# A change to a kernel

A Trainium2 kernel in Tile for eight cores. Each change is traced through the code before it is run; then its result is given, and at the end why.

## The inputs

From the reference program:

~~~python
kernel_name = 'mk_conv_attn_hybrid_d2_conv_nchw512_r4_e19f9f'
~~~

The reference program's inputs, by name, type and shape, before any split over the cores:

~~~text
x: bfloat16 [16, 128, 16, 16]
L0_conv_Wq: bfloat16 [128, 128, 3, 3]
L0_conv_Wk: bfloat16 [128, 128, 3, 3]
L0_conv_Wv: bfloat16 [128, 128, 3, 3]
L0_conv_Wc: bfloat16 [128, 128, 3, 3]
L0_conv_gamma: bfloat16 [128]
L0_conv_beta: bfloat16 [128]
L1_attn_wq_s: bfloat16 [128, 128]
L1_attn_wk_s: bfloat16 [128, 128]
L1_attn_wv_r: bfloat16 [128, 32]
L1_attn_wq_r: bfloat16 [128, 128]
L1_attn_wk_ret: bfloat16 [16, 16]
L1_attn_w_out: bfloat16 [128, 128]
L1_ffn_Wg: bfloat16 [128, 8]
L1_ffn_W1: bfloat16 [8, 128, 512]
L1_ffn_W2: bfloat16 [8, 512, 128]
~~~

## The kernel

This version passes the check below. Parts that the changes do not touch are left out, as marked.

~~~python
import numpy as np
import ml_dtypes
from contextlib import ExitStack
from concourse import mybir
import concourse.bass as bass
from concourse.libnrt import PhysicalAddress, get_dma_mask_from_physical, logical_to_physical_core_id
BF = mybir.dt.bfloat16
F32 = mybir.dt.float32
U32 = mybir.dt.uint32
ACT = mybir.ActivationFunctionType
ALU = mybir.AluOpType
AX = mybir.AxisListType
# ... lines 13 to 18 stand in the diff
    p = np.arange(128)
    ident = np.eye(128)
    center = np.eye(128) - 1.0 / 128
    ones = np.full((128, 128), 1.0 / 128)
    maskneg = np.where((p[:, None] % 8) == (p[None, :] // 16), 0.0, -1e30)
    block = ((p[:, None] // 16) == (p[None, :] // 16)).astype(np.float64)
    rep = ((p[:, None] % 16) == (p[None, :] % 16)).astype(np.float64) * (p[:, None] < 16)
    c = np.concatenate([ident, center, ones, maskneg, block, rep], axis=1).astype(ml_dtypes.bfloat16)
    nl = (p // 8) % 2
    g = [(nl == n).astype(np.float32)[:, None] / (64 * 512) * np.ones((1, 128), np.float32) for n in range(2)]
    g.append(np.tile(np.arange(8, dtype=np.float32)[None], (128, 1)))
    g.append((p % 32 == 16).astype(np.float32)[:, None])
    return c, np.ascontiguousarray(np.concatenate(g, axis=1).astype(np.float32))
def kernel(tc, ins, outs):
    nc = tc.nc
    out = outs[0]
    x = ins["x"]
    cnp, gnp = _consts()
    cten = nc.inline_tensor(cnp, name="kconst_bf")
    gten = nc.inline_tensor(gnp, name="kconst_g")
    with ExitStack() as es:
        msched = es.enter_context(ExitStack())
        msched.enter_context(tc.manual_schedule())
        sb = es.enter_context(tc.sbuf_pool(name="sb", bufs=1))
        es0 = es.enter_context(ExitStack())
        ps0 = es0.enter_context(tc.psum_pool(name="ps0", bufs=8))
        warm = sb.tile([128, 512], BF, name="warm")
        nc.vector.memset(warm[:].bitcast(U32), 0)
        pid = nc.sync.partition_id()
        pidv = nc.vector.partition_id()
        pidp = nc.gpsimd.partition_id()
        def psP(shape, dt=F32):
            return ps0.tile(shape, dt, name="psP", tag="P", bufs=8)
        cst = sb.tile([128, 6, 128], BF, name="cst")
        xl = sb.tile([128, 16, 4, 16], BF, name="xl")
        wn = [sb.tile([128, 128, 9], BF, name=f"wn{i}") for i in range(4)]
        G = sb.tile([128, 265], F32, name="G")
        wsrc = [ins[w].rearrange("o i a b -> o (i a b)") for w in ("L0_conv_Wq", "L0_conv_Wk", "L0_conv_Wv", "L0_conv_Wc")]
        def wload(eng, i):
            eng.dma_start(out=wn[i][:].rearrange("p a b -> p (a b)"), in_=wsrc[i])
        nc.scalar.dma_start(out=cst[:].rearrange("p a b -> p (a b)")[:, 0:128], in_=cten[:, 0:128])
        wload(nc.scalar, 0)
        nc.scalar.preload_act_table_set("natural_log_exp_and_others")
        start = nc.s_assert_within(nc.sync.snap(2 * pid - 1 + (pid == 0) - (pid == 7)), 0, 12, skip_runtime_bounds_check_because=WHY)
        nc.sync.dma_start(out=xl[:], in_=x.rearrange("n c h w -> c n h w")[:, :, bass.ds(start, 4), :])
        wload(nc.sync, 1)
        wload(nc.sync, 2)
        nc.sync.dma_start(out=cst[:].rearrange("p a b -> p (a b)")[:, 128:768], in_=cten[:, 128:768])
        wqs = sb.tile([128, 8, 16], BF, name="wqs")
# ... lines 68 to 71 left out
        xo = sb.tile([128, 2, 256], BF, name="xo")
        nc.sync.dma_start(out=xo[:], in_=x.rearrange("n c h w -> c n (h w)")[:, bass.ds(2 * pid, 2), :])
        wqr = sb.tile([128, 128], BF, name="wqr")
        wvr = sb.tile([128, 32], BF, name="wvr")
        wout = sb.tile([128, 128], BF, name="wout")
        wkr = sb.tile([16, 16], BF, name="wkr")
        gb = sb.tile([128, 2], BF, name="gb")
        wg = sb.tile([128, 8], BF, name="wg")
        pn = sb.tile([128, 16, 6, 18], BF, name="pn")
        pv = sb.tile([128, 6, 18, 16], BF, name="pv")
        nc.vector.memset(pn[:].rearrange("p a b c -> p (a b c)").bitcast(U32), 0)
        nc.gpsimd.memset(pv[:].rearrange("p a b c -> p (a b c)").bitcast(U32), 0)
        eps5 = sb.tile([128, 1], F32, name="eps5")
        nc.vector.memset(eps5[:], 1e-5)
        nhalf = sb.tile([128, 2], F32, name="nhalf")
        nc.vector.memset(nhalf[:], -0.5)
        rv = nc.s_assert_within(nc.vector.snap(1 + (pidv == 0) - (pidv == 7)), 0, 2, skip_runtime_bounds_check_because=WHY)
        rp = nc.s_assert_within(nc.gpsimd.snap(1 + (pidp == 0) - (pidp == 7)), 0, 2, skip_runtime_bounds_check_because=WHY)
        imk = [[sb.tile([128, 18, 16], BF, name=f"im{b}{k}") for k in range(3)] for b in range(2)]
        ev = sb.tile([128, 16, 256], BF, name="ev")
        wqp = sb.tile([128, 8, 32], BF, name="wqp")
        wkp = sb.tile([128, 8, 32], BF, name="wkp")
        rva = [sb.tile([128, 2, 33], BF, name=f"rva{b}") for b in range(2)]
        wcat = sb.tile([128, 160], BF, name="wcat")
# ... lines 96 to 98 left out
        nc.gpsimd.dma_start(out=G[:], in_=gten[:, :])
        for b in range(2):
            for k in range(3):
                nc.gpsimd.memset(imk[b][k][:].rearrange("p b c -> p (b c)").bitcast(U32), 0)
# ... lines 103 to 105 left out
        nc.sync.dma_start(out=wout[:], in_=ins["L1_attn_w_out"][:, :])
        nc.sync.dma_start(out=wg[:], in_=ins["L1_ffn_Wg"][:, :])
        w1 = sb.tile([128, 8, 512], BF, name="w1")
        w2 = sb.tile([128, 8, 4, 128], BF, name="w2")
        for q in range(2):
            s = slice(4 * q, 4 * q + 4)
            nc.sync.dma_start(out=w1[:, s, :], in_=ins["L1_ffn_W1"].rearrange("e d f -> d e f")[:, s, :])
            nc.sync.dma_start(out=w2[:, s, :, :], in_=ins["L1_ffn_W2"].rearrange("e (p k) d -> p e k d", k=4)[:, s, :, :])
        nc.gpsimd.memset(wqp[:].rearrange("p a b -> p (a b)").bitcast(U32), 0)
        nc.gpsimd.memset(wkp[:].rearrange("p a b -> p (a b)").bitcast(U32), 0)
        for b in range(2):
            nc.gpsimd.memset(rva[b][:], 1.0)
        nc.gpsimd.tensor_copy(wcat[:, 128:144], wvr[:, 16:32])
        nc.gpsimd.tensor_tensor(wcat[:, 144:160], wvr[:, 0:16], wvr[:, 16:32], ALU.subtract)
        nc.gpsimd.tensor_copy(wqp[:, :, 0:16], wqs[:])
        nc.gpsimd.tensor_copy(wkp[:, :, 0:16], wks[:])
        nc.gpsimd.memset(ev[:].rearrange("p a b -> p (a b)").bitcast(U32), 0)
# ... lines 123 to 126 left out
        ones16 = G[:, 264:265]
        nm = sb.tile([128, 2, 4, 32], BF, name="nm")
        nc.gpsimd.memset(nm[:].rearrange("p a b c -> p (a b c)").bitcast(U32), 0)
        ident = cst[:, 0, :]
# ... lines 131 to 135 left out
        iota = G[:, 256:264]
        wpd = psP([128, 512])
        def dummy(n, m=512, pd=wpd):
            for _ in range(n):
                nc.tensor.matmul(pd[:, 0:m], warm[:, 0:128], warm[:, 0:m], start=True, stop=True)
        wt = [[sb.tile([128, 5 - z, 128], BF, name=f"wt{i}{z}") for z in range(2)] for i in range(4)]
        def tap(w, t):
            return w[t // 5][:, t % 5, :]
        def wtrans_pe(i):
            pts = [psP([128, 5 - z, 128], BF) for z in range(2)]
            for t in range(9):
                nc.tensor.transpose(pts[t // 5][:, t % 5, :], wn[i][:, :, t], ident)
# ... lines 148 to 154 left out
        def gram():
            pg = psP([128, 2, 128])
            for z, w in enumerate((wqs, wks)):
                nc.tensor.matmul(pg[:, z, :], w[:].rearrange("p a b -> p (a b)"), w[:].rearrange("p a b -> p (a b)"), start=True, stop=True)
            nc.vector.tensor_tensor(gk[:], pg[:], bmask.unsqueeze(1).to_broadcast([128, 2, 128]), ALU.mult)
        def conv_qk(i):
            p = psP([128, 16, 2, 16])
            for t in range(9):
                if i == 1 and t == 5:
                    gram()
                kh, kw = t // 3, t % 3
                nc.tensor.matmul(p[:], tap(wt[i], t), pn[:, :, 1 + kh:3 + kh, kw:kw + 16], start=(t == 0), stop=(t == 8))
# ... lines 167 to 169 left out
        nc.scalar.copy(wt[0][0][:], pt0[0][:])
        nc.vector.tensor_copy(wt[0][1][:], pt0[1][:])
        nc.vector.tensor_copy(pn[:, :, bass.ds(rv, 4), 1:17], xl[:])
        dummy(3)
        pq = conv_qk(0)
        pt1 = wtrans_pe(1)
        nc.scalar.copy(wt[1][0][:], pt1[0][:])
        nc.vector.tensor_copy(wt[1][1][:], pt1[1][:])
        pt2 = wtrans_pe(2)
        q_ = sb.tile([128, 4, 128], BF, name="q_")
        nc.scalar.activation(q_[:].rearrange("c a (n x) -> c a n x", x=8), pq.rearrange("c n (a x) -> c a n x", x=8), ACT.Copy, scale=float(1.0 / np.sqrt(128.0)))
        pk = conv_qk(1)
        nc.vector.tensor_copy(wt[2][1][:], pt2[1][:])
        nc.scalar.copy(wt[2][0][:], pt2[0][:])
        pg2 = psP([128, 2, 128])
# ... lines 185 to 188 left out
        nc.scalar.copy(k_[:].rearrange("c a (x n) -> c (a x) n", x=8), pk.rearrange("c n w -> c w n"))
        pvt = [psP([128, 2, 128]) for _ in range(2)]
        def conv_v(a):
            r, h = a // 2, a % 2
            for t in range(9):
                kh, kw = t // 3, t % 3
                nc.tensor.matmul(pvt[r][:, h, :], pv[:, 1 + r + kh, kw + 8 * h:kw + 8 * h + 8, :].rearrange("c w n -> c (w n)"), tap(wt[2], t), start=(t == 0), stop=(t == 8))
        conv_v(0)
        pS = [psP([128, 2, 128]) for _ in range(2)]
        for a in range(4):
            nc.tensor.matmul(pS[a // 2][:, a % 2, :], ident, mneg, start=True, stop=False)
# ... lines 200 to 202 left out
        pg3 = psP([128, 2, 128])
# ... lines 204 to 207 left out
        E = [sb.tile([128, 2, 128], BF, name=f"E{r}") for r in range(2)]
        ssum = [sb.tile([128, 2], F32, name=f"ssum{r}") for r in range(2)]
        rs = [sb.tile([128, 2], F32, name=f"rs{r}") for r in range(2)]
# ... lines 211 to 213 left out
        for r in range(2):
            nc.vector.tensor_reduce(nmax[r][:], pS[r][:], AX.X, ALU.max, negate=True)
        for r in range(2):
            for h in range(2):
                nc.scalar.activation(E[r][:, h, :], pS[r][:, h, :], ACT.Exp, bias=nmax[r][:, h:h + 1], accum_out=ssum[r][:, h:h + 1])
        nc.vector.tensor_copy(vt[0][:], pvt[0][:])
        gq = sb.tile([128, 128], F32, name="gq")
        nc.vector.tensor_copy(gq[:], pg3[:, 1])
        nc.vector.scalar_tensor_tensor(gr[:], pg3[:, 0], 1.0, gq[:], ALU.mult, ALU.mult, accum_out=gs[:])
        nc.vector.tensor_copy(vt[1][:], pvt[1][:])
        pK = psP([128, 16])
        nc.tensor.matmul(pK[:], rep, wkr[:], start=True, stop=True)
        pE = [psP([128, 2, 128], BF) for _ in range(2)]
        pV = [psP([128, 2, 128]) for _ in range(2)]
        for r in range(2):
            for h in range(2):
                nc.tensor.transpose(pE[r][:, h, :], E[r][:, h, :], ident)
        pg4 = psP([1, 128])
        nc.tensor.matmul(pg4[:], gs[:], bmf[:], start=True, stop=True)
        nc.vector.tensor_copy(ET[0][:], pE[0][:])
        nc.scalar.copy(ET[1][:], pE[1][:])
        for r in range(2):
            nc.vector.reciprocal(rs[r][:], ssum[r][:])
            for h in range(2):
                nc.tensor.matmul(pV[r][:, h, :], ET[r][:, h, :], vt[r][:, h, :], start=True, stop=True)
        nc.vector.tensor_tensor(a2a[:, 0:2], pV[0][:], rs[0][:].unsqueeze(2).to_broadcast([128, 2, 128]), ALU.mult)
        for h in range(2):
            nc.scalar.activation(a2a[:, 2 + h, :], pV[1][:, h, :], ACT.Copy, scale=rs[1][:, h:h + 1])
        y = sb.tile([128, 512], BF, name="y")
        with tc.collective(replica_groups=GROUPS, shared_outs=[y[:]], sems=1) as cc:
            (rsem,) = cc.sems
            inc = cc.remote_dma_broadcast_einops(y[:], a2a[:].rearrange("p a b -> p (a b)"), remote_sem=rsem, rearrange="R (S a) f -> S (R a) f")
            cc.wait_inc(rsem, inc, acquire=[y[:]])
        cc = es.enter_context(tc.collective(replica_groups=GROUPS, shared_outs=[ev[:]], sems=3))
        nc.vector.tensor_scalar(gl[:], pg4[:], 200.0, 0.0, ALU.is_lt, ALU.add, accum_out=gc[:])
        wkb = sb.tile([128, 8, 16], BF, name="wkb")
        nc.vector.tensor_tensor(wkb[:], bmask.rearrange("p (a b) -> p a b", a=8), pK[:].unsqueeze(1).to_broadcast([128, 8, 16]), ALU.mult)
        pt3 = wtrans_pe(3)
        nc.scalar.copy(wt[3][0][:], pt3[0][:])
        nc.scalar.copy(wt[3][1][:], pt3[1][:])
        pW = psP([128, 2, 128], BF)
        nc.tensor.transpose(pW[:, 0, :], wkb[:].rearrange("p a b -> p (a b)"), ident)
        nc.tensor.transpose(pW[:, 1, :], wqr[:], ident)
        wTT = sb.tile([128, 2, 128], BF, name="wTT")
        nc.vector.tensor_copy(wTT[:], pW[:])
        pU = psP([128, 128])
        nc.tensor.matmul(pU[:], wTT[:, 1, :], wTT[:, 0, :], start=True, stop=True)
        nc.scalar.copy(wcat[:, 0:128], pU[:])
        safe = nc.values_load(gc[0:1, 0:1].bitcast(mybir.dt.int32), min_val=0, max_val=COUNT, skip_runtime_bounds_check_because="it counts 128 comparisons")
        es0.close()
        msched.close()
        def rest(exact, es):
            msched = es.enter_context(ExitStack())
            msched.enter_context(tc.manual_schedule())
            sb = es.enter_context(tc.sbuf_pool(name="sb1", bufs=1))
            wk = es.enter_context(tc.sbuf_pool(name="wk", bufs=2))
# ... lines 270 to 293 stand in the diff
            rstd = sb.tile([128, 2], F32, name="rstd")
            nc.scalar.activation(rstd[:], var[:], ACT.Ln, bias=eps5[:], scale=-1.0)
            nc.scalar.activation(rstd[:], rstd[:], ACT.Exp, scale=-0.5)
            z_ = [sb.tile([128, 16, 16], F32, name=f"z{n}") for n in range(2)]
            nc.vector.tensor_scalar(z_[0][:].rearrange("c a b -> c (a b)"), pT[:, 0].rearrange("c R r h x -> c (R r h x)"), mm[:, 0, 0:1], None, ALU.subtract)
            sc = sb.tile([128, 2], F32, name="sc")
            nc.vector.tensor_scalar(sc[:], rstd[:], gbf[:, 0:1], None, ALU.mult)
            nc.vector.tensor_scalar(z_[1][:].rearrange("c a b -> c (a b)"), pT[:, 1].rearrange("c R r h x -> c (R r h x)"), mm[:, 1, 0:1], None, ALU.subtract)
            for n in range(2):
                nc.scalar.activation(imk[n][1][:, 1:17, :], z_[n][:], ACT.Relu, bias=gbf[:, 1:2], scale=sc[:, n:n + 1])
                nc.vector.tensor_copy(imk[n][0][:, 1:17, 1:16], imk[n][1][:, 1:17, 0:15])
                nc.vector.tensor_copy(imk[n][2][:, 1:17, 0:15], imk[n][1][:, 1:17, 1:16])
            t1 = [sb.tile([128, 128], F32, name=f"t1{v}") for v in range(4)]
            mv1 = [sb.tile([128, 2, 2], F32, name=f"mv1{b}") for b in range(2)]
            rst1 = [sb.tile([128, 2], F32, name=f"rst1{b}") for b in range(2)]
            nmr = [sb.tile([128, 1], F32, name=f"nmr{b}") for b in range(2)]
            xt1 = [sb.tile([128, 128], BF, name=f"xt1{v}") for v in range(4)]
            xn1 = [sb.tile([128, 256], BF, name=f"xn1{b}") for b in range(2)]
            sqt = [[sb.tile([128, 2, 128], BF, name=f"sq{b}{i}") for i in range(2)] for b in range(2)]
            skt = [sb.tile([128, 2, 256], BF, name=f"sk{b}") for b in range(2)]
            u = [sb.tile([128, 2, 8, 16], F32, name=f"u{b}") for b in range(2)]
# ... lines 315 to 350 stand in the diff
                else:
                    nc.vector.tensor_scalar(sqt[b][i][:], pq[:, :, i * 128:(i + 1) * 128], 0.25, None, ALU.mult)
            def k_ev(b, pk):
                nc.vector.tensor_copy(skt[b][:], pk[:])
            def guard(b):
                if exact:
                    nc.vector.tensor_scalar(skt[b][:], skt[b][:], ones16, None, ALU.add)
                    for i in range(2):
                        for p in range(2):
                            pm = psA([128, 2, 2, 256])
                            for g in range(2):
                                for k in range(2):
                                    o = 64 * p + 32 * k
                                    nc.tensor.matmul(pm[:, k, g, :], sqt[b][i][o:o + 16, g, :], skt[b][o:o + 16, g, :], start=True, stop=True)
                            nc.vector.tensor_reduce(nm[:, :, 2 * p:2 * p + 2, 16].rearrange("q g k -> q k g"), pm[:], AX.X, ALU.max, negate=True)
                        pn_ = psA([128, 2, 128], BF)
                        for g in range(2):
# ... lines 368 to 534 stand in the diff
                evb = ev[:].rearrange("p (m b) f -> p b m f", b=2)[:, b]
                rsem = cc.sems[z]
                for arm in tc.SwitchCoreId(engines=[mybir.EngineType.Pool], n=128):
                    me = arm.logical % 8
                    base = arm.logical - me
                    tgt = PhysicalAddress.from_phys(logical_to_physical_core_id(base), arm.pa.node_id)
                    if me != 0:
                        mask = get_dma_mask_from_physical(arm.pa.phys, tgt.phys)
                        cc.remote_dma(ev[:, 2 * me + b, ks], t3[b][:, ks], remote_sem=rsem, pid=tgt.pnc, routing_id=tgt.rid, dma_engine_mask=mask)
                    else:
                        tot = 0
                        for m in range(1, 8):
                            tot += bin(get_dma_mask_from_physical(logical_to_physical_core_id(base + m), tgt.phys)).count("1")
                        if z == 0:
                            cc.wait_entry_barrier(synchronizes=[ev[:]])
                        cc.wait_inc(rsem, tot, acquire=[evb[:, :, ks]])
                if z != 1:
# ... lines 552 to 559 stand in the diff
            stats1(1)
            rsqrt1(0)
# ... lines 562 to 668 stand in the diff
        with branch.Else():
            with ExitStack() as arm:
                rest(True, arm)
~~~

## The check

Each version is built for the chip and then run in the instruction-level simulator with its race detector on. The run must end, and the outputs must be finite and agree with the reference within bounds. A version can fail by a data race, a semaphore race, a deadlock, NaN or inf, wrong values, a read of memory that it has not written, or a refusal by the build. The simulator fills memory that was never written with NaN and refuses most reads of bytes that still belong to an earlier tile. Tile gives a tile its slot at its first write; tiles of one tag take their slots in the order in which the code first writes them, while other ready work may be reordered; a deadlock over slots is found when the kernel is built.

## Change 1, to the kernel above

~~~diff
--- before.py
+++ after.py
@@ -13,6 +13,19 @@
 GROUPS = [list(range(8))]
 COUNT = int(np.float32(128).view(np.int32))
 WHY = "the core index is in range(8), so the clamped row is in range"
+ORDER = (
+    "sim 0 0, sim 0 1, exp 0 0, T1b, pu 0, xn11, exp 0 1, rva 0, qk1k, u 0, retr 0 0, sk1, sim 1 1, retr 0 1, exp 1 1, sim 1 0, pr 0, rsm 0, qk1q, red 0, "
+    "pu 1, o2 0, exp 1 0, d1 0, sq1 0, rva 1, sq1 1, sim 2 0, th 0, u 1, sim 3 0, w0 0, exp 2 0, retr 1 0, o1 0, retr 1 1, ob 0, exp 3 0, retr 2 0, rsm 1, "
+    "pr 1, sim 2 1, o2 1, red 1, T 0, sim 3 1, exp 2 1, d1 1, ao 0, X 0, t2 0, exp 3 1, retr 2 1, bn 0, tb 0, ag 0, rsm 2, pr 2, th 1, rs 0, o2 2, red 2, "
+    "w0 1, load, d1 2, xt 0, o1 1, G 0, ob 1, retr 3 0, xn 0, th 2, T 1, retr 3 1, w0 2, ao 1, up 1, o1 2, pr 3, rsm 3, X 1, up 3, red 3, silu 1, t2 1, d1 "
+    "3, L 0, o2 3, tb 1, bn 1, ob 2, th 3, ag 1, silu 3, down 1, Lc 0, w0 3, re 1, mx 0, o1 3, T 2, rs 1, up 2, dd 0, mi 0, ao 2, tw 0, ob 3, up 0, id 0, "
+    "xt 1, silu 2, cw 0, T 3, X 2, G 1, down 3, silu 0, ao 3, t2 2, X 3, xn 1, bn 2, tb 2, L 1, t2 3, up 4, ag 2, Lc 1, bn 3, tb 3, up 6, re 2, mx 1, ag 3, "
+    "silu 4, comb 1, rs 2, mi 1, re 3, dd 1, down 0, comb 3, id 1, rs 3, tw 1, xt 2, silu 6, up 7, comb 0, cw 1, G 2, xt 3, down 4, xn 2, silu 7, G 3, up "
+    "9, xn 3, L 2, comb 4, down 2, silu 9, Lc 2, up 14, mx 2, comb 2, L 3, mi 2, down 7, dd 2, silu 14, Lc 3, id 2, mx 3, up 13, mi 3, dd 3, comb 7, id 3, "
+    "down 6, tw 2, tw 3, silu 13, cw 2, up 8, comb 6, down 9, silu 8, up 15, cw 3, comb 9, down 13, silu 15, up 10, down 8, silu 10, comb 13, up 11, comb "
+    "8, down 15, silu 11, up 5, comb 15, down 10, silu 5, down 11, comb 10, up 12, comb 11, down 5, silu 12, tot 2, comb 5, down 14, fin 2, down 12, comb "
+    "14, tot 1, comb 12, tot 0, fin 1, tot 3, fin 0, fin 3 "
+)
 def input_shard_spec():
     return {}
 def _consts():
@@ -270,24 +283,34 @@
             ps = es.enter_context(tc.psum_pool(name="ps", bufs=2, reuse_waits="tile"))
             def psA(shape, dt=F32):
                 return ps.tile(shape, dt, name="psA", tag="A", bufs=2)
-            def psC(shape, dt=F32):
-                return ps.tile(shape, dt, name="psC", tag="C", bufs=4)
+            def psR(shape, dt=F32):
+                return ps.tile(shape, dt, name="psR", tag="R", bufs=2)
+            bankP = ps.tile([128, 2, 256], F32, name="bankP", tag="P", bufs=1)
+            bankM = ps.tile([128, 4, 128], F32, name="bankM", tag="M", bufs=1)
+            turn = {"P": 0, "M": 0}
+            def psP():
+                turn["P"] += 1
+                return bankP[:, turn["P"] % 2]
+            def psM(dt=F32):
+                turn["M"] += 1
+                r = bankM[:, turn["M"] % 4]
+                return r if dt == F32 else r.bitcast(BF)
             e2 = sb.tile([128, 2], F32, name="e2")
-            pT = psC([128, 2, 8, 2, 2, 8], BF)
-            pdm = psC([128, 512])
+            pT = psR([128, 2, 8, 2, 2, 8], BF)
+            pdm = psR([128, 512])
             dummy(3, pd=pdm)
             ysq = sb.tile([128, 512], BF, name="ysq")
             nc.vector.tensor_reduce(e2[:, 0:1], y[:], AX.X, ALU.add)
             nc.scalar.activation(ysq[:], y[:], ACT.Square, accum_out=e2[:, 1:2])
             for a in range(4):
                 nc.tensor.transpose(pT[:, :, :, a // 2, a % 2, :].rearrange("c n R x -> c R n x"), y[:, a * 128:(a + 1) * 128], ident)
-            pG = psC([128, 2, 2])
+            pG = psM()[:, 0:4].rearrange("p (a b) -> p a b", a=2)
             dummy(2, pd=pdm)
             for n in range(2):
                 nc.tensor.matmul(pG[:, n, :], G[:, n * 128:(n + 1) * 128], e2[:], start=True, stop=True)
             dummy(6, pd=pdm)
             mm = sb.tile([128, 2, 2], F32, name="mm")
-            nc.vector.tensor_copy(mm[:], pG[:])
+            nc.vector.tensor_copy(mm[:], pG)
             var = sb.tile([128, 2], F32, name="var")
             for n in range(2):
                 nc.vector.scalar_tensor_tensor(var[:, n:n + 1], mm[:, n, 0:1], mm[:, n, 0:1], mm[:, n, 1:2], ALU.mult, ALU.subtract)
@@ -315,36 +338,37 @@
             X = {}
             def xconv(v):
                 b, i = v // 2, v % 2
-                X[v] = (psA if b == 0 else psC)([128, 128])
-                nc.tensor.matmul(X[v][:], xo[:, b, 128 * i:128 * i + 128], ident, start=True, stop=False)
+                X[v] = psA([128, 128])[:] if b == 0 else psP()[:, 0:128]
+                nc.tensor.matmul(X[v], xo[:, b, 128 * i:128 * i + 128], ident, start=True, stop=False)
                 for n, t in enumerate((1, 4, 7, 0, 3, 6, 2, 5, 8)):
                     kh, kw = t // 3, t % 3
-                    nc.tensor.matmul(X[v][:], imk[b][kw][:, kh + 8 * i:kh + 8 * i + 8, :].rearrange("c h w -> c (h w)"), tap(wt[3], t), start=False, stop=(n == 8))
+                    nc.tensor.matmul(X[v], imk[b][kw][:, kh + 8 * i:kh + 8 * i + 8, :].rearrange("c h w -> c (h w)"), tap(wt[3], t), start=False, stop=(n == 8))
             def stats1(v):
                 b, i = v // 2, v % 2
                 st = wk.tile([128, 6], F32, name="st1")
-                nc.vector.bn_stats(st[:], X[v][:])
+                nc.vector.bn_stats(st[:], X[v])
                 nc.vector.bn_aggr(mv1[b][:, i, :], st[:])
             def rsqrt1(b):
                 nc.scalar.activation(rst1[b][:], mv1[b][:, :, 1], ACT.Ln, bias=eps5[:])
                 nc.scalar.activation(rst1[b][:], rst1[b][:], ACT.Exp, scale=-0.5)
             def norm1(b):
                 nc.vector.scalar_tensor_tensor(nmr[b][:], mv1[b][:, 1, 0:1], -1.0, rst1[b][:, 1:2], ALU.mult, ALU.mult)
-                nc.vector.tensor_scalar(xt1[2 * b][:], X[2 * b][:], mv1[b][:, 0, 0:1], rst1[b][:, 0:1], ALU.subtract, ALU.mult)
-                nc.scalar.activation(xt1[2 * b + 1][:], X[2 * b + 1][:], ACT.Identity, bias=nmr[b][:], scale=rst1[b][:, 1:2])
+                nc.vector.tensor_scalar(xt1[2 * b][:], X[2 * b], mv1[b][:, 0, 0:1], rst1[b][:, 0:1], ALU.subtract, ALU.mult)
+                nc.scalar.activation(xt1[2 * b + 1][:], X[2 * b + 1], ACT.Identity, bias=nmr[b][:], scale=rst1[b][:, 1:2])
             def trans1(b):
-                p = psC([128, 2, 128], BF)
+                p = psM(BF).rearrange("p (a b) -> p a b", a=2)
                 for i in range(2):
                     nc.tensor.transpose(p[:, i], xt1[2 * b + i][:], ident)
-                nc.vector.tensor_copy(xn1[b][:], p[:].rearrange("c a b -> c (a b)"))
+                return p
+            def xn1_ev(b, p):
+                nc.vector.tensor_copy(xn1[b][:], p.rearrange("c a b -> c (a b)"))
             def keep1(v):
-                nc.scalar.copy(t1[v][:], X[v][:])
-            def qk_pe(b):
-                pq, pk = psC([128, 2, 256]), psC([128, 2, 256])
-                for w, p in ((wkp, pk), (wqp, pq)):
-                    for g in range(2):
-                        nc.tensor.matmul(p[:, g], w[:, 4 * g:4 * g + 4, :].rearrange("p a b -> p (a b)"), xn1[b][:], start=True, stop=True)
-                return pq, pk
+                nc.scalar.copy(t1[v][:], X[v])
+            def qk_pe(b, w):
+                p = psR([128, 2, 256])
+                for g in range(2):
+                    nc.tensor.matmul(p[:, g], w[:, 4 * g:4 * g + 4, :].rearrange("p a b -> p (a b)"), xn1[b][:], start=True, stop=True)
+                return p
             def q_ev(b, i, pq, act):
                 if act:
                     nc.scalar.activation(sqt[b][i][:], pq[:, :, i * 128:(i + 1) * 128], ACT.Copy, scale=0.25)
@@ -368,167 +392,189 @@
                             nc.tensor.transpose(pn_[:, g, :], nm[:, g].rearrange("p a b -> p (a b)"), ident)
                         nc.vector.tensor_tensor(sqt[b][i][:], sqt[b][i][:], pn_[:], ALU.add)
             def u_pe(b):
-                p = psC([128, 2, 256])
+                p, r = psP().rearrange("p (a b) -> p a b", a=2), psM()[:, 0:64].rearrange("p (a b) -> p a b", a=2)
                 for k in range(2):
-                    nc.tensor.matmul(p[:, k, 0:160], xn1[b][:, k * 128:(k + 1) * 128], wcat[:], start=True, stop=True)
-                return p
+                    nc.tensor.matmul(p[:, k], xn1[b][:, k * 128:(k + 1) * 128], wcat[:, 0:128], start=True, stop=True)
+                for k in range(2):
+                    nc.tensor.matmul(r[:, k], xn1[b][:, k * 128:(k + 1) * 128], wcat[:, 128:160], start=True, stop=True)
+                return p, r
+            def rv_ev(b, p):
+                nc.vector.tensor_copy(rva[b][:, :, 0:32], p[1])
             def u_ev(b, p):
-                nc.vector.tensor_copy(rva[b][:, :, 0:32], p[:, :, 128:160])
-                nc.vector.tensor_copy(u[b][:].rearrange("p a b c -> p a (b c)"), p[:, :, 0:128])
-            Es, Rs = {}, {}
-            T = [{} for _ in range(4)]
-            def sim(v, p):
+                nc.vector.tensor_copy(u[b][:].rearrange("p a b c -> p a (b c)"), p[0])
+            Z = {"fin": set(), "sent": 0}
+            t2 = [sb.tile([128, 128], F32, name=f"t2{v}") for v in range(4)]
+            t2b = [sb.tile([128, 128], BF, name=f"t2b{v}") for v in range(4)]
+            xn2 = [sb.tile([128, 128], BF, name=f"xn2{v}") for v in range(4)]
+            cws = [sb.tile([128, 8], F32, name=f"cw{v}") for v in range(4)]
+            prod = [sb.tile([128, 8, 128], BF, name=f"prod{v}") for v in range(4)]
+            t3 = [sb.tile([128, 256], BF, name=f"t3{b}") for b in range(2)]
+            outv = out.rearrange("n c h w -> c n (h w)")
+            EXPS = 2
+            def tmp(key, v, shape, dt=F32, bufs=4):
+                Z[key, v] = wk.tile(shape, dt, name=key, bufs=bufs)
+                return Z[key, v]
+            def o_sim(v, p):
                 b, i = v // 2, v % 2
-                pa = psA([128, 2, 2, 2, 128])
+                pa = Z["pa", v, p] = psA([128, 2, 2, 2, 128])
                 for g in range(2):
                     for j in range(2):
                         for k in range(2):
                             o = 64 * p + 32 * k
                             nc.tensor.matmul(pa[:, k, g, j, :], skt[b][o:o + 32, g, j * 128:(j + 1) * 128], sqt[b][i][o:o + 32, g, :], start=True, stop=True)
-                Ea = wk.tile([128, 2, 2, 2, 128], BF, name="Ea", bufs=8)
-                nc.scalar.activation(Ea[:], pa[:], ACT.Exp)
-                Es[v, p] = Ea
-            def retr(v, p):
+            def o_exp(v, p):
+                Ea = Z["E", v, p] = wk.tile([128, 2, 2, 2, 128], BF, name="Ea", bufs=8)
+                nc.scalar.activation(Ea[:], Z["pa", v, p][:], ACT.Exp)
+            def o_retr(v, p):
                 b = v // 2
                 if p == 0:
-                    Rs[v] = psC([128, 8, 33])
+                    Z["R", v] = psR([128, 8, 33])
                 for g in range(2):
                     for k in range(2):
                         h = 4 * g + 2 * p + k
                         for j in range(2):
-                            nc.tensor.matmul(Rs[v][:, h, :], Es[v, p][:, k, g, j, :], rva[b][:, j, :], start=(j == 0), stop=(j == 1))
-            def tail_a(v):
-                R = Rs[v]
-                pr = wk.tile([128, 8, 16], F32, name="pr")
-                rsm = wk.tile([128, 8], F32, name="rsm", bufs=3)
-                dd = wk.tile([128, 8], F32, name="dd", bufs=3)
-                nc.vector.tensor_tensor(pr[:], R[:, :, 16:32], u[v // 2][:, v % 2], ALU.mult)
-                nc.vector.reciprocal(rsm[:], R[:, :, 32])
-                nc.vector.tensor_reduce(dd[:], pr[:], AX.X, ALU.add)
-                if True:
-                    nc.vector.scalar_tensor_tensor(dd[:], dd[:], -0.25, rsm[:], ALU.mult, ALU.mult)
+                            nc.tensor.matmul(Z["R", v][:, h, :], Z["E", v, p][:, k, g, j, :], rva[b][:, j, :], start=(j == 0), stop=(j == 1))
+            def o_pr(v):
+                nc.vector.tensor_tensor(tmp("pr", v, [128, 8, 16])[:], Z["R", v][:, :, 16:32], u[v // 2][:, v % 2], ALU.mult)
+            def o_rsm(v):
+                nc.vector.reciprocal(tmp("rsm", v, [128, 8])[:], Z["R", v][:, :, 32])
+            def o_red(v):
+                nc.vector.tensor_reduce(tmp("dd", v, [128, 8])[:], Z["pr", v][:], AX.X, ALU.add)
+            def o_d1(v):
+                dd = Z["dd", v]
+                if v < EXPS:
+                    nc.vector.scalar_tensor_tensor(dd[:], dd[:], -0.25, Z["rsm", v][:], ALU.mult, ALU.mult)
                     nc.vector.tensor_scalar(dd[:], dd[:], 80.0, None, ALU.min)
                 else:
-                    nc.vector.tensor_tensor(dd[:], dd[:], rsm[:], ALU.mult)
-                o2 = wk.tile([128, 8, 16], F32, name="o2", bufs=3)
-                nc.vector.tensor_tensor(o2[:], R[:, :, 0:16], rsm[:].unsqueeze(2).to_broadcast([128, 8, 16]), ALU.mult)
-                T[v].update(rsm=rsm, dd=dd, o2=o2)
-            def tail_act(v):
-                th = wk.tile([128, 8], F32, name="th")
-                if True:
-                    nc.scalar.activation(th[:], T[v]["dd"][:], ACT.Exp)
+                    nc.vector.tensor_tensor(dd[:], dd[:], Z["rsm", v][:], ALU.mult)
+            def o_o2(v):
+                nc.vector.tensor_tensor(tmp("o2", v, [128, 8, 16])[:], Z["R", v][:, :, 0:16], Z["rsm", v][:].unsqueeze(2).to_broadcast([128, 8, 16]), ALU.mult)
+            def o_th(v):
+                th = tmp("th", v, [128, 8])
+                if v < EXPS:
+                    nc.scalar.activation(th[:], Z["dd", v][:], ACT.Exp)
                 else:
-                    nc.scalar.activation(th[:], T[v]["dd"][:], ACT.Tanh, scale=0.125)
-                T[v]["th"] = th
-            def tail_b(v):
-                R, th, rsm = Rs[v], T[v]["th"], T[v]["rsm"]
-                w0 = wk.tile([128, 8], F32, name="w0")
-                if True:
+                    nc.scalar.activation(th[:], Z["dd", v][:], ACT.Tanh, scale=0.125)
+            def o_w0(v):
+                th, w0 = Z["th", v], tmp("w0", v, [128, 8])
+                if v < EXPS:
                     nc.vector.tensor_scalar(th[:], th[:], 1.0, None, ALU.add)
                     nc.vector.reciprocal(th[:], th[:])
-                    nc.vector.tensor_tensor(w0[:], th[:], rsm[:], ALU.mult)
                 else:
                     nc.vector.tensor_scalar(th[:], th[:], 0.5, 0.5, ALU.mult, ALU.add)
-                    nc.vector.tensor_tensor(w0[:], th[:], rsm[:], ALU.mult)
-                o1 = wk.tile([128, 8, 16], F32, name="o1")
-                nc.vector.tensor_tensor(o1[:], R[:, :, 16:32], w0[:].unsqueeze(2).to_broadcast([128, 8, 16]), ALU.mult)
-                ob = wk.tile([128, 128], BF, name="ob")
-                nc.vector.tensor_tensor(ob[:].rearrange("p (h c) -> p h c", h=8), o1[:], T[v]["o2"][:], ALU.add)
-                T[v]["ob"] = ob
-            aos, xn2, cws = {}, {}, {}
-            def tail_c(v, eng=None):
-                pO = psC([128, 128], BF)
-                nc.tensor.transpose(pO[:], T[v]["ob"][:], ident)
-                aos[v] = sb.tile([128, 128], BF, name=f"ao{v}")
-                (eng or nc.vector.tensor_copy)(aos[v][:], pO[:])
-            t2 = [sb.tile([128, 128], F32, name=f"t2{v}") for v in range(4)]
-            def tail_e(v):
-                pX = psC([128, 128])
-                st = wk.tile([128, 6], F32, name="st")
-                mv = wk.tile([128, 2], F32, name="mv")
-                nc.tensor.matmul(pX[:], aos[v][:], wout[:], start=True, stop=True)
-                nc.vector.tensor_tensor(t2[v][:], pX[:], t1[v][:], ALU.add)
-                nc.vector.bn_stats(st[:], t2[v][:])
-                nc.vector.bn_aggr(mv[:], st[:])
-                rst = wk.tile([128, 1], F32, name="rst2")
-                T[v].update(mv=mv, rst=rst)
-            def tail_rs(v):
-                rst, mv = T[v]["rst"], T[v]["mv"]
-                nc.scalar.activation(rst[:], mv[:, 1:2], ACT.Ln, bias=eps5[:])
-                nc.scalar.activation(rst[:], rst[:], ACT.Exp, scale=-0.5)
-            def tail_f(v):
-                xt = wk.tile([128, 128], BF, name="xt")
-                nc.vector.tensor_scalar(xt[:], t2[v][:], T[v]["mv"][:, 0:1], T[v]["rst"][:], ALU.subtract, ALU.mult)
-                T[v]["xt"] = xt
+                nc.vector.tensor_tensor(w0[:], th[:], Z["rsm", v][:], ALU.mult)
+            def o_o1(v):
+                nc.vector.tensor_tensor(tmp("o1", v, [128, 8, 16])[:], Z["R", v][:, :, 16:32], Z["w0", v][:].unsqueeze(2).to_broadcast([128, 8, 16]), ALU.mult)
+            def o_ob(v):
+                nc.vector.tensor_tensor(tmp("ob", v, [128, 8, 16], BF)[:], Z["o1", v][:], Z["o2", v][:], ALU.add)
+            def o_T(v):
+                Z["pO", v] = psM(BF)[:, 0:128]
+                nc.tensor.transpose(Z["pO", v], Z["ob", v][:].rearrange("p h c -> p (h c)"), ident)
+            def o_ao(v):
+                nc.vector.tensor_copy(tmp("ao", v, [128, 128], BF)[:], Z["pO", v])
+            def o_X(v):
+                Z["pX", v] = psM()
+                nc.tensor.matmul(Z["pX", v], Z["ao", v][:], wout[:], start=True, stop=True)
+            def o_t2(v):
+                nc.vector.tensor_tensor(t2[v][:], Z["pX", v], t1[v][:], ALU.add)
+            def o_tb(v):
                 nc.gpsimd.tensor_copy(t2b[v][:], t2[v][:])
-            def tail_g(v, eng=None):
-                pXT = psC([128, 128], BF)
-                nc.tensor.transpose(pXT[:], T[v]["xt"][:], ident)
-                xn2[v] = sb.tile([128, 128], BF, name=f"xn2{v}")
-                (eng or nc.vector.tensor_copy)(xn2[v][:], pXT[:])
-            def router_a(v):
-                pL = psC([128, 8])
-                nc.tensor.matmul(pL[:], xn2[v][:], wg[:], start=True, stop=True)
-                L = wk.tile([128, 8], F32, name="L")
-                nc.vector.tensor_copy(L[:], pL[:])
-                srt = wk.tile([128, 8], F32, name="srt")
-                idx = wk.tile([128, 8], U32, name="idx")
-                nc.vector.max(srt[:], L[:])
-                d12 = wk.tile([128, 1], F32, name="d12")
-                nc.vector.tensor_tensor(d12[:], srt[:, 0:1], srt[:, 1:2], ALU.subtract)
-                nc.vector.max_index(idx[:], srt[:], L[:])
-                idf = wk.tile([128, 8], F32, name="idf")
-                nc.vector.tensor_copy(idf[:], idx[:])
-                T[v].update(d12=d12, idf=idf)
-            def router_act(v):
-                tw = wk.tile([128, 1], F32, name="tw")
-                nc.scalar.activation(tw[:], T[v]["d12"][:], ACT.Tanh, scale=0.5)
-                T[v]["tw"] = tw
-            def router_b(v):
-                eng = nc.vector
-                tw, idf = T[v]["tw"], T[v]["idf"]
-                w12 = wk.tile([128, 2], F32, name="w12")
+            def o_bn(v):
+                nc.vector.bn_stats(tmp("st", v, [128, 6])[:], t2[v][:])
+            def o_ag(v):
+                nc.vector.bn_aggr(tmp("mv", v, [128, 2])[:], Z["st", v][:])
+            def o_re(v):
+                nc.vector.tensor_scalar(tmp("rst", v, [128, 1])[:], Z["mv", v][:, 1:2], 1e-5, None, ALU.add)
+            def o_rs(v):
+                if v < 1:
+                    rst = tmp("rst", v, [128, 1])
+                    nc.scalar.activation(rst[:], Z["mv", v][:, 1:2], ACT.Ln, bias=eps5[:])
+                    nc.scalar.activation(rst[:], rst[:], ACT.Exp, scale=-0.5)
+                else:
+                    nc.gpsimd.tensor_tensor(Z["rst", v][:], Z["rst", v][:], nhalf[:, 0:1], ALU.pow)
+            def o_xt(v):
+                nc.vector.tensor_scalar(tmp("xt", v, [128, 128], BF)[:], t2[v][:], Z["mv", v][:, 0:1], Z["rst", v][:], ALU.subtract, ALU.mult)
+            def o_G(v):
+                Z["pG", v] = psM(BF)[:, 0:128]
+                nc.tensor.transpose(Z["pG", v], Z["xt", v][:], ident)
+            def o_xn(v):
+                nc.vector.tensor_copy(xn2[v][:], Z["pG", v])
+            def o_L(v):
+                Z["pL", v] = psM()
+                nc.tensor.matmul(Z["pL", v][:, 0:8], xn2[v][:], wg[:], start=True, stop=True)
+            def o_Lc(v):
+                nc.vector.tensor_copy(tmp("L", v, [128, 8])[:], Z["pL", v][:, 0:8])
+            def o_mx(v):
+                nc.vector.max(tmp("srt", v, [128, 8])[:], Z["L", v][:])
+            def o_dd(v):
+                nc.vector.tensor_tensor(tmp("d12", v, [128, 1])[:], Z["srt", v][:, 0:1], Z["srt", v][:, 1:2], ALU.subtract)
+            def o_mi(v):
+                nc.vector.max_index(tmp("idx", v, [128, 8], U32)[:], Z["srt", v][:], Z["L", v][:])
+            def o_tw(v):
+                nc.scalar.activation(tmp("tw", v, [128, 1])[:], Z["d12", v][:], ACT.Tanh, scale=0.5)
+            def o_id(v):
+                (nc.gpsimd if v > 0 else nc.vector).tensor_copy(tmp("idf", v, [128, 8])[:], Z["idx", v][:])
+            def o_cw(v):
+                eng = nc.gpsimd if v > 0 else nc.vector
+                w12, c8, tw = tmp("w12", v, [128, 2]), tmp("c8", v, [128, 2, 8]), Z["tw", v]
                 eng.tensor_scalar(w12[:, 0:1], tw[:], 0.5, 0.5, ALU.mult, ALU.add)
                 eng.tensor_scalar(w12[:, 1:2], tw[:], -0.5, 0.5, ALU.mult, ALU.add)
-                c8 = wk.tile([128, 2, 8], F32, name="c8")
                 for z in range(2):
-                    eng.tensor_scalar(c8[:, z], iota, idf[:, z:z + 1], w12[:, z:z + 1], ALU.is_equal, ALU.mult)
-                cws[v] = sb.tile([128, 8], F32, name=f"cw{v}")
+                    eng.tensor_scalar(c8[:, z], iota, Z["idf", v][:, z:z + 1], w12[:, z:z + 1], ALU.is_equal, ALU.mult)
                 eng.tensor_tensor(cws[v][:], c8[:, 0], c8[:, 1], ALU.add)
-            hs_, po_ = {}, {}
-            prod = [sb.tile([128, 8, 128], BF, name=f"prod{v}") for v in range(4)]
-            t2b = [sb.tile([128, 128], BF, name=f"t2b{v}") for v in range(4)]
-            pF = {}
-            t3 = [sb.tile([128, 256], BF, name=f"t3{b}") for b in range(2)]
-            outv = out.rearrange("n c h w -> c n (h w)")
-            def up(s):
+            def o_load():
+                nc.scalar.preload_act_table_set("silu_and_others")
+            def o_up(s):
                 v, e0 = s // 4, 2 * (s % 4)
-                pa = psA([128, 2, 4, 128])
+                pa = Z["pu", s] = psA([128, 2, 4, 128])
                 for e in range(2):
                     for f in range(4):
                         nc.tensor.matmul(pa[:, e, f, :], w1[:, e0 + e, :].rearrange("p (a k) -> p k a", k=4)[:, f, :], xn2[v][:], start=True, stop=True)
-                hs = wk.tile([128, 2, 4, 128], BF, name="hs", bufs=3)
-                nc.scalar.activation(hs[:], pa[:], ACT.Silu)
-                hs_[s] = hs
-            def down(s):
-                v, e0 = s // 4, 2 * (s % 4)
-                po = psC([128, 2, 128])
+            def o_silu(s):
+                Z["hs", s] = wk.tile([128, 2, 4, 128], BF, name="hs", bufs=4)
+                nc.scalar.activation(Z["hs", s][:], Z["pu", s][:], ACT.Silu)
+            def o_down(s):
+                e0 = 2 * (s % 4)
+                Z["po", s] = psP().rearrange("p (a b) -> p a b", a=2)
                 for e in range(2):
                     for f in range(4):
-                        nc.tensor.matmul(po[:, e, :], hs_[s][:, e, f, :], w2[:, e0 + e, f, :], start=(f == 0), stop=(f == 3))
-                po_[s] = po
-            def comb(s):
+                        nc.tensor.matmul(Z["po", s][:, e], Z["hs", s][:, e, f, :], w2[:, e0 + e, f, :], start=(f == 0), stop=(f == 3))
+            def o_comb(s):
                 v, e0 = s // 4, 2 * (s % 4)
-                nc.vector.tensor_tensor(prod[v][:, e0:e0 + 2], po_[s][:], cws[v][:, e0:e0 + 2].unsqueeze(2).to_broadcast([128, 2, 128]), ALU.mult)
-            def total(v, e0, e1):
-                if e0 == 0:
-                    pF[v] = psC([128, 128])
-                    nc.tensor.matmul(pF[v][:], t2b[v][:], ident, start=True, stop=False)
-                for e in range(e0, e1):
-                    nc.tensor.matmul(pF[v][:], prod[v][:, e], ident, start=False, stop=(e == 7))
-            def finish(v):
+                nc.vector.tensor_tensor(prod[v][:, e0:e0 + 2], Z["po", s], cws[v][:, e0:e0 + 2].unsqueeze(2).to_broadcast([128, 2, 128]), ALU.mult)
+            def o_tot(v):
+                Z["pF", v] = psM()
+                nc.tensor.matmul(Z["pF", v], t2b[v][:], ident, start=True, stop=False)
+                for e in range(8):
+                    nc.tensor.matmul(Z["pF", v], prod[v][:, e], ident, start=False, stop=(e == 7))
+            def o_fin(v):
                 b, ks = v // 2, slice(128 * (v % 2), 128 * (v % 2) + 128)
-                nc.vector.tensor_copy(t3[b][:, ks], pF[v][:])
+                nc.vector.tensor_copy(t3[b][:, ks], Z["pF", v])
+                Z["fin"].add(v)
+                while Z["sent"] < 3 and set(range(Z["sent"] + 2)) <= Z["fin"]:
+                    gather(Z["sent"])
+                    Z["sent"] += 1
+            def o_T1b():
+                Z["t1b"] = trans1(1)
+            def o_xn11():
+                xn1_ev(1, Z["t1b"])
+            def o_qk1k():
+                Z["k1"] = qk_pe(1, wkp)
+            def o_qk1q():
+                Z["q1"] = qk_pe(1, wqp)
+            def o_sk1():
+                k_ev(1, Z["k1"])
+            def o_sq1(i):
+                q_ev(1, i, Z["q1"], False)
+                Z["sq"] = Z.get("sq", 0) + 1
+                if Z["sq"] == 2:
+                    guard(1)
+            def o_pu(b):
+                Z["pu0", b] = u_pe(b)
+            def o_rva(b):
+                rv_ev(b, Z["pu0", b])
+            def o_u(b):
+                u_ev(b, Z["pu0", b])
             def gather(z):
                 b = 0 if z == 0 else 1
                 ks = (slice(0, 256), slice(0, 128), slice(128, 256))[z]
@@ -552,8 +598,6 @@
                     ov = outv.rearrange("c (m b) f -> c b m f", b=2)[:, b]
                     nc.sync.dma_start(out=ov[:, 0], in_=t3[b][:])
                     nc.sync.dma_start(out=ov[:, 1:8], in_=evb[:, 1:8])
-            msched.close()
-            msched.enter_context(tc.manual_schedule(engines={mybir.EngineType.Activation, mybir.EngineType.SP}))
             for v in range(4):
                 xconv(v)
             stats1(0)
@@ -562,107 +606,22 @@
             norm1(0)
             stats1(2)
             stats1(3)
-            trans1(0)
+            p0 = trans1(0)
+            xn1_ev(0, p0)
             for v in range(4):
                 keep1(v)
             rsqrt1(1)
-            qk0 = qk_pe(0)
-            k_ev(0, qk0[1])
-            q_ev(0, 0, qk0[0], True)
-            q_ev(0, 1, qk0[0], True)
+            k0 = qk_pe(0, wkp)
+            q0 = qk_pe(0, wqp)
+            k_ev(0, k0)
+            q_ev(0, 0, q0, True)
+            q_ev(0, 1, q0, True)
             guard(0)
             norm1(1)
-            sim(0, 0)
-            trans1(1)
-            sim(0, 1)
-            qk1 = qk_pe(1)
-            sim(1, 0)
-            k_ev(1, qk1[1])
-            q_ev(1, 0, qk1[0], False)
-            sim(1, 1)
-            pu0 = u_pe(0)
-            u_ev(0, pu0)
-            q_ev(1, 1, qk1[0], False)
-            guard(1)
-            sim(2, 0)
-            retr(0, 0)
-            retr(0, 1)
-            tail_a(0)
-            tail_act(0)
-            sim(2, 1)
-            pu1 = u_pe(1)
-            u_ev(1, pu1)
-            tail_b(0)
-            retr(1, 0)
-            retr(1, 1)
-            sim(3, 0)
-            tail_c(0)
-            tail_e(0)
-            tail_a(1)
-            tail_act(1)
-            sim(3, 1)
-            tail_b(1)
-            retr(2, 0)
-            retr(2, 1)
-            tail_rs(0)
-            tail_c(1)
-            tail_e(1)
-            tail_a(2)
-            tail_act(2)
-            tail_f(0)
-            tail_b(2)
-            retr(3, 0)
-            retr(3, 1)
-            tail_rs(1)
-            tail_c(2)
-            tail_e(2)
-            tail_a(3)
-            tail_act(3)
-            tail_b(3)
-            tail_g(0)
-            tail_rs(2)
-            tail_c(3)
-            tail_e(3)
-            tail_rs(3)
-            up(0)
-            router_a(0)
-            up(1)
-            router_act(0)
-            tail_f(1)
-            tail_g(1)
-            router_b(0)
-            tail_f(2)
-            tail_g(2)
-            tail_f(3)
-            tail_g(3)
-            for s in range(2, 16):
-                up(s)
-                if s in (4, 8, 12):
-                    router_a(s // 4)
-                down(s - 2)
-                comb(s - 2)
-                if s in (5, 9, 13):
-                    router_act(s // 4)
-                    router_b(s // 4)
-                if s == 7:
-                    total(0, 0, 8)
-                    finish(0)
-                if s == 10:
-                    total(1, 0, 8)
-                    finish(1)
-                    gather(0)
-                if s == 14:
-                    total(2, 0, 8)
-                    finish(2)
-                    gather(1)
-            down(14)
-            comb(14)
-            down(15)
-            total(3, 0, 6)
-            comb(15)
-            total(3, 6, 8)
-            finish(3)
-            gather(2)
+            run = {k[2:]: f for k, f in locals().items() if k.startswith("o_")}
+            steps = [w.split() for w in ORDER.split(",")]
+            for w in steps:
+                run[w[0]](*map(int, w[1:]))
         with tc.If(safe >= COUNT) as branch:
             with ExitStack() as arm:
                 rest(False, arm)
~~~

### Trace

1. Hunks in order.
 - `ORDER` is a module string of step names and arguments.
 - PSUM pool `ps`: `psC` (tag C, 4 slots) goes. New are `psR` (tag R, 2 slots), `bankP` (halves of 256 fp32) and `bankM` (quarters of 128 fp32), both rotated by `turn`. `pG` moves into `bankM`.
 - `xconv` writes `psA` for b=0 and `psP` for b=1. `trans1` is split from `xn1_ev`, and `qk_pe` makes one tile per call.
 - `u_pe` writes 2x128 into P and 2x32 into M. The tail functions become `o_*`, with temporaries in `wk` (4 slots each, `hs` 4, `Ea` 8).
 - The second `manual_schedule(engines=...)` goes, so every engine keeps code order.
 - The call list becomes a loop over `ORDER`.

2. PSUM space. The largest A tile is `[128, 2, 2, 2, 128]` fp32 = 4096 B = 2 banks; two slots take 4. R tiles are at most 2048 B, so 2 banks. P is 2*256*4 = 2048 B and M is 4*128*4 = 2048 B. The sum 4+2+1+1 is 8 banks, exactly full. `pm` in `guard` is also 4096 B and fits A.

3. String handling. Literals join as "d1 " + "3", "up " + "9", "comb " + "8", "comb " + "14", all well formed, and `w.split()` drops the trailing blank. `locals().items()` is the outermost iterable of the comprehension, so it is evaluated in `rest`; every `o_` name is a step function. `o_fin` calls `gather`, which is defined before the loop runs.

4. Does any P half get overwritten before its reader? Turns: X[2]=1, X[3]=2, pu 0=3, pu 1=4, then the downs 1,3,0,4,2,7,6,9,13,8,15,10,11,5,14,12 as turns 5 to 20. X[2] and X[3] are last read by `norm1(1)` and `keep1`, before `ORDER`. `u 0` and `u 1` precede down 1. For turn k the comb of turn k-2 must come earlier: comb 1 before down 0; comb 3 before down 4; comb 0 before down 2; comb 4 before down 7; comb 2 before down 6; comb 7 before down 9; comb 6 before down 13; comb 9 before down 8; comb 13 before down 15; comb 8 before down 10; comb 15 before down 11; comb 10 before down 5; comb 11 before down 14; comb 5 before down 12. All hold.

5. The same question for M, four quarters. Turns: pG 1, trans1(0) 2, T1b 3, pu 0 4, pu 1 5, T 0 6, X 0 7, G 0 8, T 1 9, X 1 10, L 0 11, T 2 12, T 3 13, X 2 14, G 1 15, X 3 16, L 1 17, G 2 18, G 3 19, L 2 20, L 3 21, tot 2 22, tot 1 23, tot 0 24, tot 3 25. The tight stretch is "T 3, X 2, G 1, down 3, silu 0, ao 3, t2 2, X 3, xn 1, bn 2, tb 2, L 1, t2 3". L 1 takes T 3's quarter, read by `ao 3` before; G 2 takes X 2's, read by `t2 2`. At the end each tot finds its quarter read: Lc 2 and Lc 3 come long before, and tot 3 does not reach tot 2's quarter. Closed.

6. Accumulation in shared banks. By the Trainium skill's PSUM page, a start matmul clears the written-bits of its whole bank on the quadrants it writes, though not the data. Could a start cut an open group? `xconv` issues its ten matmuls in a row, `o_down` finishes f=0..3 for each e, `o_tot` issues nine in a row, and `o_retr` pairs j=0,1. No step opens a group and leaves it to another step, and TensorE stays in code order. The bf16 transposes only overwrite, at unit step and even counts. Partial sums stay intact.

7. Bank conflicts. PE writes one quarter of M while DVE reads another: T1b, then `pu 0` writing `r`, then `xn11`. The quarters are slices of one tile `bankM`, and accesses by two engines to one bank within a tensor are serialized. `norm1(1)` reads X[2] on DVE and X[3] on ACT in one bank; that pair falls under the same tracking. These edges follow code order, and every queue follows code order too, so they cannot form a cycle.

8. R slots: pdm, pT, k0, q0, k1, R0, q1, R1, R2, R3. k1 needs k0 released by `k_ev`; R0 needs q0 read; q1 needs k1 read, and `sk1` precedes `qk1q`. R1 needs q1 read: `sq1 0` and `sq1 1` precede `retr 1 0`. R2 needs R0's last reader, and `o1 0` precedes `retr 2 0`. R3 needs `o1 1`, which precedes `retr 3 0`. `o2 0` and `o2 1` are earlier still. No slot wait points forward.

9. A slots. Sims 00,01,11,10,20,30,21,31: each third allocation follows the exp of the one two before. `guard(1)` runs inside `sq1 1`, after exp 1 1 and exp 1 0. Ups 1,3,2,0,4,6,7,9,14,13,8,15,10,11,5,12 match the silu order: silu 1 and 3 before up 2, silu 2 and 0 before up 4, silu 4 before up 7, silu 6 before up 9. Closed.

10. `hs` with 4 slots and out-of-order release. Down 14 comes last but one, while silu 14 is ninth. Live sets: after silu 7 {2,6,7}; after silu 9 {6,7,9}; after silu 14 {6,9,14}; after silu 13 {9,14,13}; after silu 10 {14,15,10}; after silu 5 {14,11,5}. Never more than four. A strict ring would make silu 10 (13th) wait for down 14, while up 5 waits for silu 10: a cycle. Slots are allocated from a free pool, however, so a free one exists each time. This remains the tightest dependence on the allocator. `Ea` has 8 tiles for 8 slots; the other temporaries have at most 4 tiles for 4 slots.

11. Producers before consumers. `rva 0` and exp 0 0 precede `retr 0 0`; exp 1 0 and 1 1 precede retr 1 0 and 1 1; exp 3 1 precedes `retr 3 1`. `re 1..3` create `rst` before `rs 1..3`, and `rs 0` makes its own. cw 0 precedes comb 1; cw 1 precedes comb 4; cw 2 and cw 3 precede comb 9 and 13. Each `tot v` follows its four combs: tot 2 after 8,9,10,11; tot 1 after 5; tot 3 after 12. No `Z` key is read unset.

12. Formulas. For v>=2, 0.5*tanh(0.125*d)+0.5 equals 1/(1+exp(-0.25*d)) of v<2. `rst` by pow of (var+1e-5) to `nhalf` = -0.5 equals the Ln/Exp form. The `load` comes after the last Exp (exp 3 1, th 1, rs 0) and Ln (rs 0), so no Exp meets the silu set. GpSimd operands (`t2`, `rst`, `idx`, `c8`) are all SBUF. The Trainium skill does not say whether pow is accepted on GpSimd.

13. Gathers. fin 2, fin 1, fin 0: at fin 0 the set {0,1,2} fires gather(0), then gather(1); fin 3 fires gather(2). Semaphores and slices are as before, all `t3` writes precede, and no Pool work for fin 3 sits behind core 0's waits.

14. Weighing. No printed line gives a fault. The riskiest new access is the rotation of `bankP`, closed by each comb preceding the down two turns later; next come the free-pool use of `hs` and the pow operand on GpSimd. Forecast: it passes.

Verdict before the run: it passes the check (chance of passing: 80 in 100).

### Result

The version passed the check.

## Why change 1 passed

A near version read memory that it had not written, or went out of bounds:

~~~text
concourse.bass_interp.WorkerFailure: Worker process crashed during simulation: 1 (exit code 1), 2 (exit code 1), 3 (exit code 1), 4 (exit code 1), 5 (exit code 1), 6 (exit code 1), 7 (exit code 1), 8 (exit code 1)
Worker 1 raised RuntimeError: Attempt to read data for sbuf tensor t30_529 (id: 129) accessed memory that's partially uninitialized
(The other workers' errors are in this exception's `raised`, and on stderr.)
~~~

From that version to this one:

~~~diff
--- before.py
+++ after.py
@@ -403,5 +403,5 @@
             def u_ev(b, p):
                 nc.vector.tensor_copy(u[b][:].rearrange("p a b c -> p a (b c)"), p[0])
-            Z = {}
+            Z = {"fin": set(), "sent": 0}
             t2 = [sb.tile([128, 128], F32, name=f"t2{v}") for v in range(4)]
             t2b = [sb.tile([128, 128], BF, name=f"t2b{v}") for v in range(4)]
@@ -551,6 +551,8 @@
                 b, ks = v // 2, slice(128 * (v % 2), 128 * (v % 2) + 128)
                 nc.vector.tensor_copy(t3[b][:, ks], Z["pF", v])
-                if v > 0:
-                    gather(v - 1)
+                Z["fin"].add(v)
+                while Z["sent"] < 3 and set(range(Z["sent"] + 2)) <= Z["fin"]:
+                    gather(Z["sent"])
+                    Z["sent"] += 1
             def o_T1b():
                 Z["t1b"] = trans1(1)
~~~

The easiest place to break is the send order. `ORDER` ends "fin 2, ... fin 1, tot 3, fin 0, fin 3", so batch 0's second half is finished before its first. `gather(0)` sends `t3[b][:, ks]` with `ks` = `slice(0, 256)`, so it needs both fin 0 and fin 1.

The passing line is `while Z["sent"] < 3 and set(range(Z["sent"] + 2)) <= Z["fin"]:`. After fin 2 the set is {2}, after fin 1 {1, 2}; neither holds {0, 1}, so nothing is sent. At fin 0 it is {0, 1, 2}: `gather(0)` goes, then `gather(1)`. Fin 3 releases `gather(2)`.

The near version had `if v > 0:` and `gather(v - 1)`. Fin 2 issued `gather(1)`, whose columns 0 to 127 of `t3[1]` fin 2 had just written. Fin 1 then issued `gather(0)` while columns 0 to 127 of `t3[0]` had no writer yet. The message names `t30_529`, and `name=f"t3{b}"` with b=0 gives `t30`; "partially uninitialized" fits the half-written tile. The message does not name the reader; it is likely `cc.remote_dma` or the sync DMA of `t3[b][:]`.

The deciding rule, a read must follow its write in code order, comes from the code and the message.

On a chip. No chip run of this version is shown, and a pass in the simulator leaves that open.

The trace in hindsight. The forecast was right. Step 13 decides it: "at fin 0 the set {0,1,2} fires gather(0), then gather(1)" recounts correctly against `ORDER`. Step 14 ranked `bankP` as riskiest and left this gate out, though it is the line whose absence failed.

Step 10 is false in "the other temporaries have at most 4 tiles for 4 slots": `st1` in `stats1` takes four tiles from `wk`, whose default is 2 slots. Each is released by its `bn_aggr`, so nothing breaks. Its `hs` live sets recount correctly, peaking at three.

The bank turns in steps 4 and 5 recount correctly too. The build settles the free-pool reading of `hs` in step 10, and the simulator accepted pow on GpSimd from step 12. Step 13's "Semaphores and slices are as before" can be checked: the body of `gather` is printed in full in the kernel, and the diff changes none of its lines.

To carry over. When a change reorders finishing steps by a table, check every send that was tied to one step's index: list all the slices the send reads and confirm that each has its writer earlier in the new order.
